# A change to a kernel

A Trainium2 kernel in raw Bass. Each change is traced through the code before it is run; then its result is given, and at the end why.

## The inputs

From the reference program:

~~~python
kernel_name = 'mk_recurrent_d1_jaxref_r8_e7a584'
_drawn_inputs = setup_inputs
def setup_inputs(seed: int=0):
    np.random.seed(seed)
    _w = jnp.asarray
    def _L0_attn_setup():
        import jax, jax.numpy as jnp
        import numpy as np
        DIM = 512
        N_HEADS = 32
        HEAD_DIM = DIM // N_HEADS
        key = jax.random.key(seed)
        k0, k1, k2, k3, k4 = jax.random.split(key, 5)
        B, T = (2, 256)
        x = jax.random.normal(k0, (B, T, DIM), dtype=jnp.float32)
        s = 1.0 / np.sqrt(DIM)
        wq = jax.random.normal(k1, (DIM, DIM), dtype=jnp.float32) * s
        wk = jax.random.normal(k2, (DIM, HEAD_DIM), dtype=jnp.float32) * s
        wv = jax.random.normal(k3, (DIM, HEAD_DIM), dtype=jnp.float32) * s
        wo = jax.random.normal(k4, (DIM, DIM), dtype=jnp.float32) * s
        return {'x': x, 'wq': wq, 'wk': wk, 'wv': wv, 'wo': wo}
    _L0_attn_in = _L0_attn_setup()
    def _L0_ffn_setup():
        import jax, jax.numpy as jnp
        import numpy as np
        THRESHOLD = 3.0
        def _ste_quant_rows(a):
            scale = jnp.max(jnp.abs(a), axis=-1, keepdims=True) / 127.0
            scale = jnp.maximum(scale, 1e-08)
            q = jnp.clip(jnp.round(a / scale), -127.0, 127.0) * scale
            return a + jax.lax.stop_gradient(q - a)
        def _linear8bit(x, W, b):
            col_max = jnp.max(jnp.abs(x), axis=tuple(range(x.ndim - 1)))
            outlier = col_max > THRESHOLD
            x_in = jnp.where(outlier, 0.0, x)
            x_out = jnp.where(outlier, x, 0.0)
            y = _ste_quant_rows(x_in) @ _ste_quant_rows(W).T
            y = y + x_out @ W.T + b
            return y
        key = jax.random.key(seed)
        k1, k2, k3, k4, k5 = jax.random.split(key, 5)
        dim1, dim2 = (512, 2048)
        x = jax.random.normal(k1, (4, 256, dim1), dtype=jnp.float32)
        W1 = jax.random.normal(k2, (dim2, dim1), dtype=jnp.float32) * 0.02
        b1 = jax.random.normal(k3, (dim2,), dtype=jnp.float32) * 0.01
        W2 = jax.random.normal(k4, (dim1, dim2), dtype=jnp.float32) * 0.02
        b2 = jax.random.normal(k5, (dim1,), dtype=jnp.float32) * 0.01
        return {'x': x, 'W1': W1, 'b1': b1, 'W2': W2, 'b2': b2}
    _L0_ffn_in = _L0_ffn_setup()
    _d = {'L0_attn_x': _L0_attn_in['x'], 'L0_attn_wq': _L0_attn_in['wq'], 'L0_attn_wk': _L0_attn_in['wk'], 'L0_attn_wv': _L0_attn_in['wv'], 'L0_attn_wo': _L0_attn_in['wo'], 'L0_ffn_W1': _L0_ffn_in['W1'], 'L0_ffn_b1': _L0_ffn_in['b1'], 'L0_ffn_W2': _L0_ffn_in['W2'], 'L0_ffn_b2': _L0_ffn_in['b2']}
    _x0 = _d['L0_attn_x']
    _d['L0_attn_x'] = jax.random.normal(jax.random.fold_in(jax.random.key(seed), 1), (4, 512, 512), dtype=_x0.dtype)
    del _x0
    return _d
def setup_inputs(seed=0):
    import zlib
    import numpy as np
    out = dict(_drawn_inputs(seed))
    spreads = {}
    factors = {'L0_ffn_b1': 64.0, 'L0_ffn_b2': 62.185}
    for name, (base, spread) in spreads.items():
        noise = np.random.default_rng([zlib.crc32(name.encode()), seed]).standard_normal(out[name].shape)
        drawn = base * np.exp(spread * noise) if base else spread * noise
        out[name] = jnp.asarray(drawn.astype(out[name].dtype))
    for name, factor in factors.items():
        out[name] = (out[name] * factor).astype(out[name].dtype)
    return out
~~~

## The kernel

This version passes the check below. Parts that the changes do not touch are left out, as marked.

~~~python
from contextlib import ExitStack
import concourse.bass as bass
from concourse import mybir
ALU = mybir.AluOpType
ACT = mybir.ActivationFunctionType
AX_X = mybir.AxisListType.X
F32 = mybir.dt.float32
F32R = mybir.dt.float32r
BF16 = mybir.dt.bfloat16
P = 128
BANK = 512
LN_EPS = 1e-5
# ... lines 13 to 17 left out
def block_layernorm_attention_ffn(nc, x, wq, wk, wv, wo, W1, b1, W2, b2, out):
    B, T, D = x.shape
# ... lines 20 to 22 left out
    N = B * T
    KT = D // P
    NT = N // P
    QT = T // P
    FT = F // P
# ... lines 28 to 30 left out
    assert T == BANK and D == BANK and HD == 16 and H * HD == D
# ... lines 32 to 36 left out
    SPILL = 7
    h_d = nc.dram_tensor("h_scratch", (SPILL, P, N), F32, kind="Internal").ap()
    w2t_d = nc.dram_tensor("w2t_scratch", (FT, P, D), F32, kind="Internal").ap()
    with ExitStack() as whole:
# ... lines 41 to 45 left out
        ps = whole.enter_context(nc.psum_tensor("ps", [P, 8, BANK], F32))
# ... lines 47 to 67 left out
        def fill_spare(i):
            spare = slice(6 * HD, P)
# ... lines 70 to 80 left out
        xth = [sp_(f"xth{i}", [P, KT, BANK], F32R) for i in range(2)]
        xtl = [sp_(f"xtl{i}", [P, KT, BANK], F32R) for i in range(2)]
# ... lines 83 to 120 left out
        def stack_queries(sp, u):
            b, f = divmod(u, KT)
            tok = slice(T * b, T * (b + 1))
            for hp in range(NPAIR):
                src = slice(2 * HD * hp, 2 * HD * (hp + 1))
# ... lines 126 to 140 left out
        def rows_of(g):
            return slice(QT * (g % 2), QT * (g % 2 + 1))
        with nc.Block() as block:
# ... lines 144 to 231 left out
            def _(act):
# ... lines 233 to 236 left out
                def high(use, dst):
                    n = a_at[use]
                    act.wait_ge(s_pa, n + 1)
                    nc.scalar.copy(dst, ps[:, n % 8, :]).then_inc(s_pah, 1)
                deviation(0)
                act.wait_ge(s_wload["wkv"], 16 * 7)
                nc.scalar.copy(wkvh[:, :, :], wkv_in[:, :, :]).then_inc(s_wh, 1)
                act.wait_ge(s_wload["wq"], 16)
                nc.scalar.copy(wqh[:, :, :], wq_in).then_inc(s_wh, 1)
                for kind, g, k in a_order:
# ... lines 247 to 252 left out
                    if kind == "kv":
# ... lines 254 to 257 left out
                        nc.scalar.copy(kvf, ps[:, n % 8, :])
                        nc.scalar.copy(kvh.bitcast(F32R), ps[:, n % 8, :]).then_inc(s_pah, 1)
                    if kind == "q":
                        high(("q", g, k), big_h[:, k, T * g:T * (g + 1)])
                    if kind == "b1":
                        act.wait_ge(s_wload["wo"], 16)
                        nc.scalar.copy(woh[:, :, :], wo_in).then_inc(s_wh, 1)
            @block.vector
            def _(dve):
# ... lines 267 to 271 left out
                def layernorm(g):
                    r = slice(QT * g, QT * (g + 1))
# ... lines 274 to 357 left out
            def _(pe):
# ... lines 359 to 372 left out
                for kind, g, k in a_order:
# ... lines 374 to 388 left out
                    if kind == "q":
                        if g == 0 and k == 0:
                            pe.wait_ge(s_wl, 2)
                        c = slice(P * k, P * (k + 1))
# ... lines 393 to 413 left out
        NP_ = NPAIR * sum(T - P * k for k in range(QT))
        probs = [sa(f"probs{p}", [P, NP_]) for p in range(2)]
        P_OFF = [NPAIR * sum(T - P * j for j in range(k)) for k in range(QT)]
# ... lines 417 to 499 left out
        def projected(g, after=0):
# ... lines 501 to 512 left out
        def tail_tile(g, after=0):
# ... lines 514 to 531 left out
        with nc.Block() as block:
            def evict(act, b, j):
# ... lines 534 to 538 left out
                nc.scalar.copy(projected_rows(i), ps[:, bank_of(("o", b, j)), :]).then_inc(s_ob, 1)
# ... lines 540 to 650 left out
            def _(act):
                for g in range(STEPS):
# ... lines 653 to 665 left out
                    if u >= 0:
                        act.wait_ge(s_d2, 3 * (u + 1))
                        nc.scalar.copy(attended(big_h, u),
# ... lines 669 to 673 left out
                    if maximized(g, MAX_AT + 1) >= 0:
# ... lines 675 to 679 left out
                        nc.scalar.copy(mhl[:, :], ps[0:2 * HPF, MISCB, :]).then_inc(s_mh, 1)
# ... lines 681 to 684 left out
                    if i >= 0:
                        act.wait_ge(s_tt, i + 1)
                        nc.scalar.copy(big_h[:, :, P * i:P * (i + 1)],
# ... lines 688 to 774 left out
            def _(pe):
                def max_piece(u, c):
# ... lines 777 to 785 left out
                    for qt, own, p0, npar in PIECES[m]:
                        rows = slice(0, P if own else 6 * HD)
                        keys = slice(P * qt, P * qt + P) if own else slice(0, P * qt)
# ... lines 789 to 831 left out
                def project(b, j, k):
# ... lines 833 to 838 left out
                    c = slice(P * j, P * (j + 1))
# ... lines 840 to 861 left out
                            pv(unit_at(g, at), p, group)
                    if maximized(g, MAX_AT) >= 0:
                        maxima(maximized(g, MAX_AT))
                    if projected(g)[0] >= 0:
                        project(*projected(g))
                    i = tail_tile(g)
                    if i >= 0:
                        pe.wait_ge(s_tr[i % 2], 16 * (i // 2 + 1))
                        if i < NMAX:
                            pe.wait_ge(s_red, CH * U)
                        else:
                            pe.wait_ge(s_xlo, i - NMAX + 1)
                        for k in range(KT):
                            last = nc.tensor.transpose(ps[:, MAXB[i % NMAX], P * k:P * (k + 1)],
                                                       tail_rows[:, i % 2, P * k:P * (k + 1)], ident[:, :])
                        last.then_inc(s_tt, 1)
        attn_ctx.close()
        ffn = ExitStack()
        sf = sb_in(ffn)
        ON = FT - SPILL
        h_on = sf("h_on", [P, ON, N])
        absmax = sf("absmax", [P, N])
        w2_scale = sf("w2_scale", [P, KT])
        magic2 = sf("magic2", [P, FT])
        am2 = sf("am2", [P, NT])
        h_scale = sf("h_scale", [P, NT])
        h_rec = sf("h_rec", [P, NT])
        w1n_0 = sf("w1n0", [P, D])
        w2n = sf("w2n", [P, F])
        habs = sf("habs", [P, N])
        one = ExitStack()
        s1 = sb_in(one)
        NC = N // BANK
        xe = [ob[:, i, :] for i in range(2)]
        w1n = [w1n_0, s1("w1n1", [P, D])]
        w1t = [w1t_0, s1("w1t_second", [P, D])]
        w1h = [s1(f"w1h{i}", [P, KT, P], F32R) for i in range(2)]
        w1l = [s1(f"w1l{i}", [P, KT, P], F32R) for i in range(2)]
# ... lines 900 to 905 stand in the diff
        s_w2n = sem("w2_loaded")
        s_w2st = sem("w2_scale_step")
        s_w2s = sem("w2_scaled")
        s_aux = sem("aux_full")
        s_w1hi = sem("w1_high")
        s_w1lo = sem("w1_low")
        s_w2ev = sem("w2_evicted")
        s_w2st_d = [sem(f"w2_stored{i}") for i in range(2)]
        s_hb = sem("h_full")
        s_he = sem("h_evicted")
        s_hst = [sem(f"h_stored{i}") for i in range(2)]
        s_cm = sem("feature_max_step")
        s_c2 = sem("feature_magic_ready")
        s_ab = sem("h_abs_ready")
        s_acc = sem("absmax_step")
        s_t2 = sem("absmax_transposed")
        def w2_chunk(f):
            return 1 if f else NC - 1
        def late_x(f, c):
            return range(EARLY + 2 * c - 2, EARLY + 2 * c) if f == 0 and c in (1, 2) else ()
        aux = [("w1", 0)]
        for f in range(FT):
            for c in range(NC):
                aux += [("x", i) for i in late_x(f, c)]
                if c == w2_chunk(f):
                    aux.append(("w2", f))
                if c == 2 and f + 1 < FT:
                    aux.append(("w1", f + 1))
        aux_at = {use: n for n, use in enumerate(aux)}
        one.close()
        two = ExitStack()
        s2 = sb_in(two)
        HALF = N // 2
        rec_row, w2_row = w2n, w1n_0
        b2_row = s2("b2_row", [P, D])
        hq = [habs[:, HALF * i:HALF * (i + 1)] for i in range(2)]
        hl_ = [s2(f"hload{i}", [P, HALF]) for i in range(2)]
        w2f = [ob[:, i, :] for i in range(2)]
# ... lines 944 to 947 left out
        RB = KT
        hqh = [big_h[:, i, 0:HALF] for i in range(RB)]
        hql = [big_l[:, i, 0:HALF] for i in range(RB)]
        w2h = [big_h[:, i, HALF:HALF + D] for i in range(RB)]
        w2l = [big_l[:, i, HALF:HALF + D] for i in range(RB)]
        HT = HALF // P
        ab4 = absmax[:, :].rearrange("p (i d) -> p i d", i=4)
        yb = [ab4[:, i, :] for i in range(4)] + [yb2[:, i, :] for i in range(4)]
        assert len(yb) == HT
        ORDER = list(range(SPILL, FT)) + list(range(SPILL))
        M2 = 2 * FT
        loads = [m for m in range(M2) if ORDER[m % FT] < SPILL]
        load_at = {m: n for n, m in enumerate(loads)}
        s_b2 = sem("b2_loaded")
        s_sc = sem("token_scale_step")
        s_bc = sem("broadcast_full")
        s_rr = sem("broadcast_evicted")
        s_rm2 = sem("first_rows_scaled")
        s_r1 = sem("first_rows_rounded")
        s_r2 = sem("first_rows_high")
        s_r3 = sem("first_rows_low")
        s_w2f = [sem(f"w2f_loaded{i}") for i in range(2)]
        s_hl = [sem(f"hload_loaded{i}") for i in range(2)]
        s_q1 = sem("h_scaled")
        s_q2 = sem("h_rounded")
        s_q3 = sem("h_high")
        s_q4 = sem("h_low")
        s_v2 = sem("w2_rounded")
        s_v3 = sem("w2_high2")
        s_v4 = sem("w2_low2")
        s_mm = sem("round_multiplied")
        s_sum = sem("sums_complete")
        s_y1 = sem("y_scaled")
        s_y2 = sem("y_biased")
        s_y3 = sem("y_biased_by_vector")
        s_g = sem("gate_ready")
        s_sol = [sem(f"attended_loaded{i}") for i in range(LB)]
        s_late = [sem(f"late_rows_loaded{i}") for i in range(HT)]
        s_gz = sem("gated")
        s_z = sem("residual_added")
# ... lines 988 to 994 stand in the diff
            return h_on[:, i - HT, 0:D], h_on[:, i - HT, D:2 * D]
        def round_multiplied(engine, m):
            hf, kk = divmod(m, FT)
            if kk == FT - 1:
                engine.wait_ge(s_sum, HT * (hf + 1))
            else:
                engine.wait_ge(s_mm, (FT - 1) * hf + kk + 1)
        with nc.Block() as block:
            def abs_h(act, f):
                act.wait_ge(s_c2, 2 * (f + 1))
                if f:
                    act.wait_ge(s_acc, f + 1)
                nc.scalar.activation(habs[:, :], h_tile(f), ACT.Abs, scale=inl2[:, f:f + 1]).then_inc(s_ab, 1)
            def h_tile(f):
                return hs[f % 2][:, :] if f < SPILL else h_on[:, f - SPILL, :]
            @block.sync
            def _(sp):
                def load_x(i):
                    if i < EARLY + 2:
                        sp.wait_ge(s_obs[(i - EARLY) % 2], 16 * (NT // 2 - 1))
                    else:
                        sp.wait_ge(s_aux, aux_at[("x", i - 2)] + 1)
                    sp.dma_start(xe[(i - EARLY) % 2], xe_d[P * i:P * (i + 1), :]).then_inc(s_xel[(i - EARLY) % 2], 16)
                def load_w1(f):
# ... lines 1019 to 1024 stand in the diff
                load_w1(2)
                sp.dma_start(w2n[:, :], W2[0:P, :]).then_inc(s_w2n, 16)
                for i in range(EARLY + 2, NT):
                    load_x(i)
# ... lines 1029 to 1034 stand in the diff
                                 w2e[f % 2][:, :].rearrange("p (q o) -> p q o", q=KT)).then_inc(s_w2st_d[f % 2], 16)
                    if part == KT - 1 and j + 1 < KT:
                        sp.dma_start(w2n[:, :], W2[P * (j + 1):P * (j + 2), :]).then_inc(s_w2n, 16)
                    if f < SPILL:
                        sp.wait_ge(s_he, NC * (f + 1))
                        sp.dma_start(h_d[f, :, :], hs[f % 2][:, :]).then_inc(s_hst[f % 2], 16)
# ... lines 1041 to 1050 stand in the diff
                    if n >= 2:
                        sp.wait_ge(s_q1, loads[n - 2])
                    sp.dma_start(hl_[n % 2][:, :], h_d[ORDER[kk], :, HALF * hf:HALF * (hf + 1)]
                                 ).then_inc(s_hl[n % 2], 16)
                def load_last(i):
                    if LB <= i < HT:
                        sp.wait_ge(s_z, i - LB + 1)
                    if i == HT:
                        sp.wait_ge(s_q1, FT + ON - 1)
                    loaded = s_sol[i % LB] if i < HT else s_late[i - HT]
                    so_to, x_to = partners(i)
                    sp.dma_start(so_to, so_d[P * i:P * (i + 1), :]).then_inc(loaded, 16)
                    sp.dma_start(x_to, x_rows[P * i:P * (i + 1), :]).then_inc(loaded, 16)
# ... lines 1064 to 1073 stand in the diff
                for i in range(2):
                    sp.wait_ge(s_obs[i], 16 * (NT // 2 - 1))
                for i in range(LB):
                    load_last(i)
                for m in range(M2):
                    if m in load_at and load_at[m] + 2 < len(loads):
                        load_h(load_at[m] + 2)
                    if m + 2 < M2:
                        load_w2(m + 2)
                    i = m - FT - 4
                    if 0 <= i < HT:
                        store(i)
                        if i + LB < HT:
                            load_last(i + LB)
                    if FT + ON <= m:
                        for i in range(HT + (m - FT - ON) * HT // SPILL, HT + (m - FT - ON + 1) * HT // SPILL):
                            load_last(i)
                for i in range(HT, NT):
                    store(i)
                for i in range(HT):
                    sp.wait_ge(s_out[i], 16 * NT // HT)
            @block.gpsimd
            def _(pool):
                nc.gpsimd.memset(absmax[:, :], 0.0).then_inc(s_acc, 1)
                def round_w1(f):
                    pool.wait_ge(s_w1m, f + 1)
                    nc.gpsimd.tensor_tensor(w1t[f % 2][:, :], w1t[f % 2][:, :], magic_row[:, :],
                                            ALU.subtract).then_inc(s_w1r, 1)
                for f in range(FT):
                    if f + 1 < FT:
                        round_w1(f + 1)
                pool.wait_ge(s_b2, 16)
                def bias(i):
                    pool.wait_ge(s_y1, i + 1)
                    nc.gpsimd.tensor_tensor(yb[i % HT], yb[i % HT], b2_row[:, :], ALU.add).then_inc(s_y2, 1)
                def residual(i):
                    pool.wait_ge(s_gz, i + 1)
                    nc.gpsimd.tensor_tensor(yb[i % HT], yb[i % HT], partners(i)[1],
                                            ALU.add).then_inc(s_z, 1)
                for i in range(NT):
                    if i not in BIAS_BY_DVE:
                        bias(i)
                    if i % HT:
                        residual(i - 1)
                    if i % HT == HT - 1:
# ... lines 1119 to 1124 stand in the diff
                    if f >= 2:
                        act.wait_ge(s_hb, NC * (f - 1))
                    nc.scalar.copy(w1h[f % 2][:, :, :].rearrange("p k f -> p (k f)"),
                                   ps[:, 4 + n % 4, :]).then_inc(s_w1hi, 1)
                def high_x(i):
                    n = aux_at[("x", i)]
                    act.wait_ge(s_aux, n + 1)
                    nc.scalar.copy(big_h[:, :, P * i:P * (i + 1)],
                                   ps[:, 4 + n % 4, :].rearrange("p (k t) -> p k t", k=KT)).then_inc(s_xh, 1)
                high_w1(0)
                for f in range(FT):
                    for c in range(NC):
                        for i in late_x(f, c):
                            high_x(i)
                        if c == w2_chunk(f):
                            n = aux_at[("w2", f)]
                            act.wait_ge(s_aux, n + 1)
                            if f >= 2:
                                act.wait_ge(s_w2st_d[f % 2], 16 * (f // 2))
                            nc.scalar.copy(w2e[f % 2][:, :], ps[:, 4 + n % 4, :]).then_inc(s_w2ev, 1)
                        act.wait_ge(s_hb, NC * f + c + 1)
                        if c == 0 and 2 <= f < SPILL:
                            act.wait_ge(s_hst[f % 2], 16 * (f // 2))
                            act.wait_ge(s_cm, f - 1)
                        nc.scalar.activation(h_tile(f)[:, BANK * c:BANK * (c + 1)], ps[:, c, :], ACT.Identity,
                                             bias=b1_col[:, f:f + 1], scale=w1_scale[:, f:f + 1]).then_inc(s_he, 1)
                        if c == (0 if f == FT - 1 else 1) and f:
                            abs_h(act, f - 1)
                        if c == 2 and f + 1 < FT:
                            high_w1(f + 1)
# ... lines 1155 to 1188 stand in the diff
                        silu(m - FT - 2)
                for i in range(HT, NT):
                    silu(i)
            @block.vector
            def _(dve):
                def scale_w1(f):
                    dve.wait_ge(s_w1n[f % 2], 16 * (f // 2 + 1))
                    nc.vector.tensor_reduce(cst[:, 0:1], w1n[f % 2][:, :], AX_X, ALU.max,
                                            apply_absolute_value=True).then_inc(s_w1st, 1)
                    dve.wait_ge(s_w1st, 3 * f + 1)
                    nc.vector.tensor_scalar(w1_scale[:, f:f + 1], cst[:, 0:1], 1.0 / QMAX, SCALE_MIN, ALU.mult,
                                            ALU.max).then_inc(s_w1st, 1)
                    dve.wait_ge(s_w1st, 3 * f + 2)
                    nc.vector.reciprocal(cst[:, 1:2], w1_scale[:, f:f + 1]).then_inc(s_w1st, 1)
                    dve.wait_ge(s_w1st, 3 * f + 3)
                    if f >= 2:
                        dve.wait_ge(s_aux, aux_at[("w1", f - 2)] + 1)
                    nc.vector.scalar_tensor_tensor(out=w1t[f % 2][:, :], in0=w1n[f % 2][:, :], scalar=cst[:, 1:2],
                                                   in1=magic_row[:, :], op0=ALU.mult, op1=ALU.add).then_inc(s_w1m, 1)
                def low_w1(f):
                    n = aux_at[("w1", f)]
                    dve.wait_ge(s_w1hi, f + 1)
                    nc.vector.tensor_tensor(w1l[f % 2][:, :, :].rearrange("p k f -> p (k f)"), ps[:, 4 + n % 4, :],
                                            w1h[f % 2][:, :, :].rearrange("p k f -> p (k f)").bitcast(F32),
                                            ALU.subtract).then_inc(s_w1lo, 1)
                def low_x(i):
                    n = aux_at[("x", i)]
                    dve.wait_ge(s_xh, i + 1)
                    nc.vector.tensor_tensor(big_l[:, :, P * i:P * (i + 1)],
                                            ps[:, 4 + n % 4, :].rearrange("p (k t) -> p k t", k=KT),
                                            big_h[:, :, P * i:P * (i + 1)].bitcast(F32),
                                            ALU.subtract).then_inc(s_xlo, 1)
                def scale_w2(j):
                    dve.wait_ge(s_w2n, 16 * (j + 1))
                    nc.vector.tensor_reduce(cst[:, 2:3], w2n[:, :], AX_X, ALU.max,
                                            apply_absolute_value=True).then_inc(s_w2st, 1)
                    dve.wait_ge(s_w2st, 3 * j + 1)
                    nc.vector.tensor_scalar(w2_scale[:, j:j + 1], cst[:, 2:3], 1.0 / QMAX, SCALE_MIN, ALU.mult,
# ... lines 1227 to 1231 left out
                def feature_max(f):
                    dve.wait_ge(s_he, NC * (f + 1))
                    nc.vector.tensor_reduce(inl2[:, f:f + 1], h_tile(f), AX_X, ALU.max,
                                            apply_absolute_value=True).then_inc(s_cm, 1)
                    dve.wait_ge(s_cm, f + 1)
                    nc.vector.tensor_scalar(magic2[:, f:f + 1], inl2[:, f:f + 1], THRESHOLD, MAGIC, ALU.is_le,
                                            ALU.mult).then_inc(s_c2, 1)
                    nc.vector.tensor_scalar(inl2[:, f:f + 1], inl2[:, f:f + 1], THRESHOLD, None,
                                            ALU.is_le).then_inc(s_c2, 1)
                def accumulate_max(f):
                    dve.wait_ge(s_ab, f + 1)
                    dve.wait_ge(s_acc, f + 1)
                    nc.vector.tensor_tensor(absmax[:, :], absmax[:, :], habs[:, :], ALU.max).then_inc(s_acc, 1)
                def token_scales(g):
                    r = slice(QT * g, QT * (g + 1))
                    dve.wait_ge(s_t2, g + 1)
                    nc.vector.tensor_reduce(am2[:, r], ps[:, 4 + g, :].rearrange("p (j f) -> p j f", j=QT), AX_X,
                                            ALU.max).then_inc(s_sc, 1)
                    dve.wait_ge(s_sc, 3 * g + 1)
                    nc.vector.tensor_scalar(h_scale[:, r], am2[:, r], 1.0 / QMAX, SCALE_MIN, ALU.mult,
                                            ALU.max).then_inc(s_sc, 1)
                    dve.wait_ge(s_sc, 3 * g + 2)
                    nc.vector.reciprocal(h_rec[:, r], h_scale[:, r]).then_inc(s_sc, 1)
                def quantize_w2(m):
                    f = ORDER[m % FT]
                    dve.wait_ge(s_w2f[m % 2], 16 * (m // 2 + 1))
                    if m >= 2:
                        dve.wait_ge(s_v4, m - 1)
                    nc.vector.tensor_scalar(w2f[m % 2], w2f[m % 2], magic2[:, f:f + 1],
                                            magic2[:, f:f + 1], ALU.add, ALU.subtract).then_inc(s_v2, 1)
                def quantize_h(m):
                    hf, kk = divmod(m, FT)
                    f = ORDER[kk]
                    t = slice(HALF * hf, HALF * (hf + 1))
# ... lines 1266 to 1271 left out
                    if m == FT:
                        dve.wait_ge(s_rr, NC + 1)
                    if m == 2:
                        dve.wait_ge(s_r3, NC // 2)
                    if m > 2:
                        dve.wait_ge(s_q4, m - 2)
                    nc.vector.tensor_tensor(hq[m % 2], src, rec_row[:, t], ALU.mult).then_inc(s_q1, 1)
                    dve.wait_ge(s_q1, m)
                    nc.vector.tensor_scalar(hq[m % 2], hq[m % 2], magic2[:, f:f + 1],
                                            magic2[:, f:f + 1], ALU.add, ALU.subtract).then_inc(s_q2, 1)
                def low_w2(m):
                    dve.wait_ge(s_v3, m + 1)
                    nc.vector.tensor_tensor(w2l[m % RB], w2f[m % 2], w2h[m % RB].bitcast(F32),
                                            ALU.subtract).then_inc(s_v4, 1)
                def low_h(m):
                    dve.wait_ge(s_q3, m)
                    nc.vector.tensor_tensor(hql[m % RB], hq[m % 2], hqh[m % RB].bitcast(F32),
                                            ALU.subtract).then_inc(s_q4, 1)
                def scale_rows(c):
                    dve.wait_ge(s_rr, c + 2)
                    r = slice(BANK * c, BANK * (c + 1))
                    nc.vector.tensor_tensor(hq[0][:, r], h_on[:, 0, r], rec_row[:, r], ALU.mult).then_inc(s_rm2, 1)
                def round_rows(c):
                    dve.wait_ge(s_rm2, c + 1)
                    r = slice(BANK * c, BANK * (c + 1))
                    nc.vector.tensor_scalar(hq[0][:, r], hq[0][:, r], magic2[:, SPILL:SPILL + 1],
                                            magic2[:, SPILL:SPILL + 1], ALU.add, ALU.subtract).then_inc(s_r1, 1)
                def low_rows(c):
                    dve.wait_ge(s_r2, c + 1)
                    r = slice(BANK * c, BANK * (c + 1))
                    nc.vector.tensor_tensor(hql[0][:, r], hq[0][:, r], hqh[0][:, r].bitcast(F32),
                                            ALU.subtract).then_inc(s_r3, 1)
                def take(i):
                    if i == 0:
                        dve.wait_ge(s_rr, NC + 1)
                    dve.wait_ge(s_sum, i + 1)
                    if i >= HT:
                        dve.wait_ge(s_out[i % HT], 16)
                    nc.vector.scalar_tensor_tensor(out=yb[i % HT], in0=ps[:, i % HT, :],
                                                   scalar=h_scale[:, i:i + 1], in1=w2_row[:, :],
                                                   op0=ALU.mult, op1=ALU.mult).then_inc(s_y1, 1)
                def add_bias(i):
                    dve.wait_ge(s_y1, i + 1)
                    nc.vector.tensor_tensor(yb[i % HT], yb[i % HT], b2_row[:, :], ALU.add).then_inc(s_y3, 1)
                def gate(i):
                    dve.wait_ge(s_g, i + 1)
                    if i < HT:
                        dve.wait_ge(s_sol[i % LB], 32 * (i // LB + 1))
                    else:
                        dve.wait_ge(s_late[i - HT], 32)
                    nc.vector.tensor_tensor(yb[i % HT], yb[i % HT], partners(i)[0],
                                            ALU.mult).then_inc(s_gz, 1)
                low_w1(0)
                scale_w1(1)
                scale_w2(0)
                for f in range(FT):
                    if f == 0:
                        for i in range(EARLY, NT):
                            low_x(i)
                    if f:
                        feature_max(f - 1)
                    if f + 2 < FT:
                        scale_w1(f + 2)
                    if f + 1 < FT:
                        low_w1(f + 1)
                    if f % KT == KT - 1 and f + 1 < FT:
                        scale_w2((f + 1) // KT)
                    if f:
                        accumulate_max(f - 1)
                f = FT - 1
# ... lines 1342 to 1349 stand in the diff
                                            ALU.max, apply_absolute_value=True).then_inc(s_cm, 1)
                dve.wait_ge(s_cm, f + NC)
                nc.vector.tensor_reduce(inl2[:, f:f + 1], cmax[:, :], AX_X, ALU.max).then_inc(s_cm, 1)
                dve.wait_ge(s_cm, f + NC + 1)
                nc.vector.tensor_scalar(magic2[:, f:f + 1], inl2[:, f:f + 1], THRESHOLD, MAGIC, ALU.is_le,
                                        ALU.mult).then_inc(s_c2, 1)
                nc.vector.tensor_scalar(inl2[:, f:f + 1], inl2[:, f:f + 1], THRESHOLD, None,
                                        ALU.is_le).then_inc(s_c2, 1)
# ... lines 1358 to 1384 stand in the diff
                            take(i)
                    if 0 <= m - FT - 3 < HT:
                        gate(m - FT - 3)
                dve.wait_ge(s_b2, 16)
                take(HT)
                for i in range(HT + 1, NT):
                    take(i)
                    if i in BIAS_BY_DVE:
                        add_bias(i)
                    if i > HT + 1:
                        gate(i - 2)
                gate(NT - 2)
                gate(NT - 1)
            @block.tensor
            def _(pe):
                def aux_bank(use):
                    n = aux_at[use]
                    if n >= 4:
                        kind, i = aux[n - 4]
                        pe.wait_ge({"x": s_xlo, "w1": s_w1lo, "w2": s_w2ev}[kind], i + 1)
                    return ps[:, 4 + n % 4, :]
                def transpose_x(i):
                    dst = aux_bank(("x", i))
                    pe.wait_ge(s_xel[(i - EARLY) % 2], 16 * ((i - EARLY) // 2 + 1))
                    for k in range(KT):
                        last = nc.tensor.transpose(dst[:, P * k:P * (k + 1)], xe[(i - EARLY) % 2][:, P * k:P * (k + 1)],
                                                   ident[:, :])
                    last.then_inc(s_aux, 1)
                def transpose_w1(f):
                    dst = aux_bank(("w1", f))
                    pe.wait_ge(s_w1r, f + 1)
                    for k in range(KT):
                        last = nc.tensor.transpose(dst[:, P * k:P * (k + 1)], w1t[f % 2][:, P * k:P * (k + 1)],
                                                   ident[:, :])
                    last.then_inc(s_aux, 1)
                def transpose_w2(f):
                    j, part = divmod(f, KT)
                    dst = aux_bank(("w2", f))
                    pe.wait_ge(s_w2s, j + 1)
                    for q in range(KT):
                        c = P * (KT * part + q)
                        last = nc.tensor.transpose(dst[:, P * q:P * (q + 1)], w2n[:, c:c + P], ident[:, :])
                    last.then_inc(s_aux, 1)
                def spread(src, bank):
                    for j in range(QT):
                        last = nc.tensor.matmul(ps[:, bank, P * j:P * (j + 1)], src[:, j:j + 1].broadcast_to([P, P]),
                                                ident[:, :], start=True, stop=True)
                    last.then_inc(s_bc, 1)
                transpose_w1(0)
                for f in range(FT):
                    pe.wait_ge(s_w1lo, f + 1)
                    for c in range(NC):
                        for i in late_x(f, c):
                            transpose_x(i)
                        if c == w2_chunk(f):
                            transpose_w2(f)
                        if c == 2 and f + 1 < FT:
                            transpose_w1(f + 1)
                        if f == 0:
                            pe.wait_ge(s_xlo, QT * (c + 1))
                        if f:
                            pe.wait_ge(s_he, NC * (f - 1) + c + 1)
                        t = slice(BANK * c, BANK * (c + 1))
                        dst = ps[:, c, :]
                        for k in range(KT):
                            nc.tensor.matmul(dst, w1h[f % 2][:, k, :], big_h[:, k, t], start=(k == 0), stop=False)
                            nc.tensor.matmul(dst, w1h[f % 2][:, k, :], big_l[:, k, t], start=False, stop=False)
                            last = nc.tensor.matmul(dst, w1l[f % 2][:, k, :], big_h[:, k, t], start=False,
                                                    stop=(k == KT - 1))
                        last.then_inc(s_hb, 1)
                pe.wait_ge(s_he, NC * FT)
# ... lines 1456 to 1467 stand in the diff
                    nc.tensor.matmul(ps[:, i, :], hqh[m % RB][:, t], w2h[m % RB], start=(kk == 0), stop=False)
                    nc.tensor.matmul(ps[:, i, :], hqh[m % RB][:, t], w2l[m % RB], start=False, stop=False)
                    return nc.tensor.matmul(ps[:, i, :], hql[m % RB][:, t], w2h[m % RB], start=False,
                                            stop=(kk == FT - 1))
                def ready(m):
                    pe.wait_ge(s_v4, m + 1)
                    pe.wait_ge(s_q4, m)
                def spread_scales(g):
                    pe.wait_ge(s_sc, 3 * g + 3)
# ... lines 1477 to 1489 stand in the diff
                    elif i >= QT:
                        pe.wait_ge(s_sc, 3 * (i - QT) + 1)
                    last = multiply(0, i)
                last.then_inc(s_mm, 1)
                for m in range(1, M2 - TOGETHER):
                    hf, kk = divmod(m, FT)
                    ready(m)
                    for i in range(HT):
                        if hf and kk == 0:
                            pe.wait_ge(s_y1, i + 1)
                        last = multiply(m, i)
                        if kk == FT - 1:
                            last.then_inc(s_sum, 1)
                    if kk < FT - 1:
                        last.then_inc(s_mm, 1)
                for n in range(HT + AHEAD * (TOGETHER - 1)):
                    for r in range(TOGETHER):
                        m, i = M2 - TOGETHER + r, n - AHEAD * r
                        if i == 0:
                            ready(m)
                        if 0 <= i < HT:
                            last = multiply(m, i)
                            if r == TOGETHER - 1:
                                last.then_inc(s_sum, 1)
        two.close()
        ffn.close()
_INS = ["L0_attn_x", "L0_attn_wq", "L0_attn_wk", "L0_attn_wv", "L0_attn_wo", "L0_ffn_W1", "L0_ffn_b1",
        "L0_ffn_W2", "L0_ffn_b2"]
_OUTS = [((4, 512, 512), "float32")]
def kernel(**inputs):
    import numpy as _np
    import concourse.bacc as _bacc
    from concourse import mybir as _mybir
    from concourse.bass_utils import run_bass_kernel_spmd as _run
    nc = _bacc.Bacc("TRN2", target_bir_lowering=False, num_devices=1)
    arrays, args = {}, []
    for name in _INS:
        a = _np.ascontiguousarray(inputs[name])
# ... lines 1528 to 1536 left out
~~~

## The check

Each version is built for the chip and then run in the instruction-level simulator with its race detector on. The run must end, and the outputs must be finite and agree with the reference within bounds. A version can fail by a data race, a semaphore race, a deadlock, NaN or inf, wrong values, a read of memory that it has not written, or a refusal by the build. The simulator fills memory that was never written with NaN and refuses most reads of bytes that still belong to an earlier tile. The race detector takes semaphore waits and drains, with what follows from them, as order. Queue order serves between TensorE's matmuls and transposes, except in the row-tile case below; on another engine it does not order a compute instruction's write after an earlier compute instruction's read, whatever the distance. It also counts as data races, when nothing orders them, two engines on one PSUM bank and 32-partition quadrant, reads included; two matmuls from different row tiles of one tiling mode into one bank and quadrant; and two Pool instructions in which different Q7 cores both read or both write the same 16 partitions, the cores being counted from each operand's start partition. A wait on an engine's compute instruction covers its earlier compute instructions. Most reads of SBUF or PSUM bytes last written under another tensor's name are refused, padding included.

## Change 1, to the kernel above

~~~diff
--- before.py
+++ after.py
@@ -900,6 +900,7 @@
         w2e = [s1(f"w2e{i}", [P, D]) for i in range(2)]
         hs = [s1(f"hs{i}", [P, N]) for i in range(2)]
         cst = s1("cst", [P, 4])
+        last_abs = hs[0]
         inl2 = s1("inl2", [P, FT])
         cmax = s1("cmax", [P, NC])
         s_xel = [sem(f"xe_loaded{i}") for i in range(2)]
@@ -988,7 +989,7 @@
         s_out = [sem(f"out_stored{i}") for i in range(HT)]
         BIAS_BY_DVE = (HT + 1, HT + 3, HT + 5, HT + 6, HT + 7)
         TOGETHER, AHEAD = 3, 1
-        REC_BANK = (0, 1, 4, 5)
+        REC_BANK = (0, 1, 6, 7)
         def partners(i):
             if i < HT:
                 return sob[i % LB][:, :], xb[i % LB][:, :]
@@ -1019,6 +1020,10 @@
                     if f >= 2:
                         sp.wait_ge(s_w1m, f - 1)
                     sp.dma_start(w1n[f % 2][:, :], W1[P * f:P * (f + 1), :]).then_inc(s_w1n[f % 2], 16)
+                def load_w2(m):
+                    if m >= 2:
+                        sp.wait_ge(s_v4, m - 1)
+                    sp.dma_start(w2f[m % 2], w2t_d[ORDER[m % FT], :, :]).then_inc(s_w2f[m % 2], 16)
                 load_x(EARLY)
                 load_x(EARLY + 1)
                 load_w1(1)
@@ -1029,6 +1034,10 @@
                 for f in range(FT):
                     if f + 3 < FT:
                         load_w1(f + 3)
+                    if f == FT - 1:
+                        for i in range(2):
+                            sp.wait_ge(s_w2st_d[1 - i], 16 * (FT // 2 - 1 + i))
+                            load_w2(i)
                     j, part = divmod(f, KT)
                     sp.wait_ge(s_w2ev, f + 1)
                     sp.dma_start(w2t_d[KT * part:KT * (part + 1), :, P * j:P * (j + 1)].rearrange("q p o -> p q o"),
@@ -1041,10 +1050,6 @@
                 for i in range(2):
                     sp.wait_ge(s_w2st_d[i], 16 * FT // 2)
                     sp.wait_ge(s_hst[i], 16 * ((SPILL + 1 - i) // 2))
-                def load_w2(m):
-                    if m >= 2:
-                        sp.wait_ge(s_v4, m - 1)
-                    sp.dma_start(w2f[m % 2], w2t_d[ORDER[m % FT], :, :]).then_inc(s_w2f[m % 2], 16)
                 def load_h(n):
                     m = loads[n]
                     hf, kk = divmod(m, FT)
@@ -1064,10 +1069,9 @@
                 def store(i):
                     sp.wait_ge(s_z, i + 1)
                     sp.dma_start(out_rows[P * i:P * (i + 1), :], yb[i % HT]).then_inc(s_out[i % HT], 16)
-                load_w2(0)
-                load_w2(1)
                 sp.wait_ge(s_hb, NC * FT)
                 sp.wait_ge(s_he, NC * FT)
+                sp.wait_ge(s_acc, FT + NC + 1)
                 load_h(0)
                 load_h(1)
                 sp.dma_start(b2_row[:, :], b2.rearrange("(o n) -> o n", o=1).broadcast_to([P, D])).then_inc(s_b2, 16)
@@ -1119,6 +1123,18 @@
                         residual(i)
             @block.scalar
             def _(act):
+                def silu(i):
+                    done = sum(j in BIAS_BY_DVE for j in range(i + 1))
+                    if i in BIAS_BY_DVE:
+                        act.wait_ge(s_y3, done)
+                    else:
+                        act.wait_ge(s_y2, i + 1 - done)
+                    nc.scalar.activation(yb[i % HT], yb[i % HT], ACT.Silu).then_inc(s_g, 1)
+                def high_w2(m):
+                    act.wait_ge(s_v2, m + 1)
+                    if m >= RB:
+                        round_multiplied(act, m - RB)
+                    nc.scalar.copy(w2h[m % RB], w2f[m % 2]).then_inc(s_v3, 1)
                 def high_w1(f):
                     n = aux_at[("w1", f)]
                     act.wait_ge(s_aux, n + 1)
@@ -1155,34 +1171,29 @@
                         if f == FT - 1:
                             t = slice(BANK * c, BANK * (c + 1))
                             act.wait_ge(s_he, NC * f + c + 1)
-                            if c == 0:
-                                act.wait_ge(s_acc, f + 1)
-                            nc.scalar.activation(habs[:, t], h_tile(f)[:, t], ACT.Abs).then_inc(s_ab, 1)
-                def silu(i):
-                    done = sum(j in BIAS_BY_DVE for j in range(i + 1))
-                    if i in BIAS_BY_DVE:
-                        act.wait_ge(s_y3, done)
-                    else:
-                        act.wait_ge(s_y2, i + 1 - done)
-                    nc.scalar.activation(yb[i % HT], yb[i % HT], ACT.Silu).then_inc(s_g, 1)
-                def high_w2(m):
-                    act.wait_ge(s_v2, m + 1)
-                    if m >= RB:
-                        round_multiplied(act, m - RB)
-                    nc.scalar.copy(w2h[m % RB], w2f[m % 2]).then_inc(s_v3, 1)
+                            if c == NC - 1:
+                                high_w2(0)
+                            nc.scalar.activation(last_abs[:, t], h_tile(f)[:, t], ACT.Abs).then_inc(s_ab, 1)
                 act.wait_ge(s_bc, 1)
                 nc.scalar.copy(w2_row[:, :], ps[:, 0, :]).then_inc(s_rr, 1)
-                high_w2(0)
-                for g in range(NC):
+                def copy_rec(g):
                     act.wait_ge(s_bc, g + 2)
                     nc.scalar.copy(rec_row[:, BANK * g:BANK * (g + 1)], ps[:, REC_BANK[g], :]).then_inc(s_rr, 1)
-                    if g < NC // 2:
-                        r = slice(BANK * g, BANK * (g + 1))
-                        act.wait_ge(s_r1, g + 1)
-                        nc.scalar.copy(hqh[0][:, r], hq[0][:, r]).then_inc(s_r2, 1)
+                def high_rows(c):
+                    r = slice(BANK * c, BANK * (c + 1))
+                    act.wait_ge(s_r1, c + 1)
+                    nc.scalar.copy(hqh[0][:, r], hq[0][:, r]).then_inc(s_r2, 1)
+                high_w2(1)
+                copy_rec(0)
+                copy_rec(1)
+                high_rows(0)
+                high_rows(1)
+                copy_rec(2)
+                copy_rec(3)
                 for m in range(M2):
+                    if m > 1:
+                        high_w2(m)
                     if m:
-                        high_w2(m)
                         act.wait_ge(s_q2, m)
                         nc.scalar.copy(hqh[m % RB], hq[m % 2]).then_inc(s_q3, 1)
                     if 0 <= m - FT - 2 < HT:
@@ -1342,8 +1353,10 @@
                 def take_last(c):
                     t = slice(BANK * c, BANK * (c + 1))
                     dve.wait_ge(s_ab, f + c + 1)
-                    nc.vector.scalar_tensor_tensor(out=absmax[:, t], in0=habs[:, t], scalar=inl2[:, f:f + 1],
+                    nc.vector.scalar_tensor_tensor(out=absmax[:, t], in0=last_abs[:, t], scalar=inl2[:, f:f + 1],
                                                    in1=absmax[:, t], op0=ALU.mult, op1=ALU.max).then_inc(s_acc, 1)
+                quantize_w2(0)
+                quantize_w2(1)
                 for c in range(NC):
                     dve.wait_ge(s_he, NC * f + c + 1)
                     nc.vector.tensor_reduce(cmax[:, c:c + 1], h_tile(f)[:, BANK * c:BANK * (c + 1)], AX_X,
@@ -1358,27 +1371,29 @@
                 dve.wait_ge(s_c2, 2 * (f + 1))
                 dve.wait_ge(s_acc, f + 1)
                 take_last(0)
+                low_w2(0)
+                token_scales(0)
                 take_last(1)
-                quantize_w2(0)
                 take_last(2)
-                token_scales(0)
-                take_last(3)
                 token_scales(1)
-                low_w2(0)
                 scale_rows(0)
                 round_rows(0)
                 scale_rows(1)
                 low_rows(0)
                 round_rows(1)
+                take_last(3)
                 token_scales(2)
                 low_rows(1)
                 token_scales(3)
+                low_w2(1)
                 for m in range(M2):
                     if m + 1 < M2:
                         quantize_h(m + 1)
-                        quantize_w2(m + 1)
+                        if m:
+                            quantize_w2(m + 1)
+                    if m > 1:
+                        low_w2(m)
                     if m:
-                        low_w2(m)
                         low_h(m)
                     if m == FT:
                         for i in range(HT):
@@ -1456,12 +1471,13 @@
                 spread(w2_scale, 0)
                 for kind, i in aux[-4:]:
                     pe.wait_ge({"x": s_xlo, "w1": s_w1lo, "w2": s_w2ev}[kind], i + 1)
-                for c in range(NC):
+                def transpose_max(c):
                     pe.wait_ge(s_acc, FT + c + 1)
                     for j in range(QT):
                         t = BANK * c + P * j
                         last = nc.tensor.transpose(ps[:, 4 + c, P * j:P * (j + 1)], absmax[:, t:t + P], ident[:, :])
                     last.then_inc(s_t2, 1)
+                transpose_max(0)
                 def multiply(m, i):
                     kk = m % FT
                     t = slice(P * i, P * (i + 1))
@@ -1477,13 +1493,18 @@
                     spread(h_rec[:, QT * g:QT * (g + 1)], REC_BANK[g])
                 pe.wait_ge(s_rr, 1)
                 spread_scales(0)
+                transpose_max(1)
+                transpose_max(2)
                 spread_scales(1)
                 pe.wait_ge(s_v4, 1)
                 for i in range(HT):
                     if i % QT == 0:
                         pe.wait_ge(s_r3, i // QT + 1)
+                    if i == QT - 1:
+                        transpose_max(3)
                     if i == QT:
                         spread_scales(2)
+                    if i == QT + 1:
                         spread_scales(3)
                     if i in REC_BANK:
                         pe.wait_ge(s_rr, REC_BANK.index(i) + 2)
~~~

### Trace

1. Hunks in order.
 - `last_abs = hs[0]` gives a second name to a phase-one SBUF tile.
 - `REC_BANK` goes from (0, 1, 4, 5) to (0, 1, 6, 7).
 - `load_w2` is defined earlier on SP. At f == 15, `load_w2(0)` and `load_w2(1)` are issued behind waits on `s_w2st_d`.
 - The old definition and the two old calls go. Before `load_h(0)` comes a new `sp.wait_ge(s_acc, FT + NC + 1)`.
 - ACT: `silu` and `high_w2` move up, `high_w2(0)` runs at f=15, c=3, the last Abs goes to `last_abs`, and `copy_rec`/`high_rows` are reordered. The ACT wait on `s_acc` is removed.
 - DVE: `take_last` reads `last_abs`; `quantize_w2(0)`, `quantize_w2(1)`, `low_w2` and `token_scales` are reordered.
 - PE: the four max transposes become `transpose_max(c)`, interleaved with the spreads and the first `multiply` round.

2. Sizes: N=2048, KT=4, NT=16, QT=4, FT=16, NC=4, HALF=1024, HT=8, RB=4, M2=32, SPILL=7.

3. Early w2 loads: are the rows complete in DRAM? Store f fills `w2t_d[KT*part:KT*(part+1)]` with part = f % 4. `ORDER[0]` is 7, in part 1, so stores 1, 5, 9, 13, all odd. The wait for i=0 is `s_w2st_d[1]` at 16*7 = 112, which is the seven odd stores 1 to 13. `ORDER[1]` is 8, part 2, stores 2, 6, 10, 14; the wait is `s_w2st_d[0]` at 128, the eight even stores. Both are exact totals at that point, because store 15 is issued afterwards. Closed.

4. Destination of those loads: `w2f[i]` is `ob[:, i, :]`, the same bytes as `xe[i]`, with no renaming of the tensor. The x transposes belong to f=0, and SP has passed `s_w2ev >= 15` by then, which PE reaches only afterwards. Closed.

5. `high_w2(0)` writes `big_h[:, 0, 1024:1536]`, which PE reads as x for c=2. ACT calls it at f=15, c=3 after `act.wait_ge(s_hb, NC * f + c + 1)` = 64, so every W1 matmul is complete. `low_w2(0)` writes `big_l` after `s_v3`, so it inherits that order. DVE reaches `quantize_w2(0)` before any part of the cmax loop, and its load depends only on store 14, so this circle does not lock: ACT gets `s_v2 >= 1`.

6. `last_abs` against earlier users of `hs[0]`. The last h tile there is f=6. `feature_max(6)` and `abs_h(6)` are covered through `s_c2`, and through `s_ab` then `s_acc` in the later `abs_h` calls. The DRAM store of f=6 reads it too, raising `s_hst[0]` to 64. Does ACT wait for that? Its last such wait is 48, at f=6. At f=14, however, ACT waits `s_w2st_d[0] >= 112`, which covers store 12, a later SP DMA over 128 partitions. The Trainium skill (DMA page) says that the semaphore write lands after every earlier write from that SDMA engine, but that completion is not FIFO in general because k may differ. Here both have 128 as the slowest dimension, so k=16 for both and the later full count implies the earlier store's data landed. The chip is ordered; whether the race detector credits it is not settled by the printed lines. This stays a possible fault.

7. PSUM banks. `transpose_max(0..3)` use banks 4 to 7. `spread_scales(2)` now writes bank 6, read by `token_scales(2)`, after `s_sc >= 9`; `spread_scales(3)` writes bank 7 after `s_sc >= 12`. Both follow their readers. For i=4 and 5, `multiply` takes the `elif i >= QT` wait, `s_sc` 1 and 4, after the reads of banks 4 and 5. For i=6 and 7 it waits `s_rr` 4 and 5, the copies out of banks 6 and 7. Closed.

8. Does the interleave lock? `token_scales(2)` needs `s_t2 >= 3`, issued by PE before the first multiply. `low_rows(1)` follows it and gives `s_r3 = 2` for i=4. `token_scales(3)` needs `transpose_max(3)`, issued at i=3, which needs `take_last(3)`, placed on DVE before `token_scales(2)`. ACT's `copy_rec(2)` needs `s_bc` 4 from the spread at i=4, and ACT has only `high_rows` before it. No cycle there.

9. The new SP wait: what value can `s_acc` reach? `FT + NC + 1` = 21. Increments:
 - Pool: `nc.gpsimd.memset(absmax[:, :], 0.0).then_inc(s_acc, 1)`, one.
 - DVE loop: `if f: accumulate_max(f - 1)` for f = 1..15, that is tiles 0 to 14, fifteen. Total 16.
 - `take_last(0)` to `take_last(3)`, one each. Total 20.
 
 The other waits agree. `take_last` begins after `dve.wait_ge(s_acc, f + 1)` = 16. `transpose_max(c)` waits `FT + c + 1`, that is 17, 18, 19, 20, one for each piece. So piece 3 is complete at 20 = FT + NC, and 21 asks for one increment more.

10. Could another increment exist? The printed bodies of the Block for this phase show none; the omitted lines 1227 to 1231 are the tail of `scale_w2`, and 1266 to 1271 lie inside `quantize_h`. `scale_w2` ends before the loop's later trips, so an increment there would make the exact counts in `accumulate_max` and `transpose_max` pass early. The printed waits are tight only for 20.

11. Consequence. SP stands at `sp.wait_ge(s_acc, 21)` after 20 arrive. Behind it are `load_h(0)`, the `b2_row` load and the m loop with `load_w2(2)`. DVE at m=1 calls `quantize_w2(2)`, which waits `s_w2f[0] >= 32`; only `load_w2(2)` raises that from 16. ACT's `high_w2(2)` waits `s_v2 >= 3`, and PE's `ready(2)` waits `s_v4 >= 3`. Pool waits `s_b2 >= 16`. Every engine is waiting, and none can add to `s_acc`. This happens on every schedule.

12. Remaining place: `scale_rows` writes `hq[0]`, half of `habs`. The last reader is `accumulate_max(14)`, and DVE has waited `s_acc >= 16` since. Removing ACT's wait is harmless to `habs`, which it no longer writes there. Closed.

13. Weighing: the `hs[0]` store of step 6 is only a possible race, and is ordered by later full-width DMA completions on the chip. The `s_acc` target of 21 against a total of 20 is certain. The forecast is a hang, with SP stuck ahead of `load_h(0)`.

Verdict before the run: it deadlocks (chance of passing: 4 in 100).

### Result

The version deadlocked.

~~~text
DeadlockException: Deadlock detected!
simulate(): machine quiescent with 44 timeline(s) still parked — deadlock:
  core 0 I-7232: parked on SemWait { wait: SyncWait { sync_type: semaphore, id: 199, ant_name: Some("absmax_step"), wait_mode: sem_ge_imm, wait_value: Some(21), wait_reg: None }, receive_overhead_ns: 0 }
  core 0 I-7433: parked on SemWait { wait: SyncWait { sync_type: semaphore, id: 201, ant_name: Some("b2_loaded"), wait_mode: sem_ge_imm, wait_value: Some(16), wait_reg: None }, receive_overhead_ns: 8 }
  core 0 I-7800: parked on SemWait { wait: SyncWait { sync_type: semaphore, id: 217, ant_name: Some("w2_rounded"), wait_mode: sem_ge_imm, wait_value: Some(3), wait_reg: None }, receive_overhead_ns: 8 }
  core 0 I-8382: parked on SemWait { wait: SyncWait { sync_type: semaphore, id: 209, ant_name: Some("w2f_loaded0"), wait_mode: sem_ge_imm, wait_value: Some(32), wait_reg: None }, receive_overhead_ns: 11 }
  core 0 I-9971: parked on SemWait { wait: SyncWait { sync_type: semaphore, id: 216, ant_name: Some("h_low"), wait_mode: sem_ge_imm, wait_value: Some(1), wait_reg: None }, receive_overhead_ns: 29 }
[cut]
~~~

## Trying a fix

Steps 9 to 11 found this fault. `absmax_step`, wait value 21, is SP's `s_acc` wait against a total of 20; `b2_loaded`, `w2_rounded` and `w2f_loaded0` are Pool, ACT and DVE. `h_low` at 1 is PE in `ready(1)`, not `ready(2)`: `low_h(1)` stands behind `quantize_w2(2)`. The list is cut.

~~~diff
--- before.py
+++ after.py
@@ -1072,5 +1072,5 @@
                 sp.wait_ge(s_hb, NC * FT)
                 sp.wait_ge(s_he, NC * FT)
-                sp.wait_ge(s_acc, FT + NC + 1)
+                sp.wait_ge(s_acc, FT + NC)
                 load_h(0)
                 load_h(1)
~~~

The total of 20 arrives with `take_last(3)`, the last reader of `last_abs`, so the wait still guards the reused bytes and now ends. `take_last(3)` needs nothing that SP issues after the wait, so no circle remains. The risk is a fault hidden behind the hang; as for the `hs[0]` store of step 6, the later stores counted by `s_w2st_d[0]` use the same rings, whose later writes follow its reads. That makes a pass likely. Chance of passing: 88 in 100.

The patched version passed the check.

The run confirms that a target of 20 ends the hang and that no race or wrong value lay behind it in the simulator; the patched version was not run on a chip. The patch cures the fault and gives up nothing of the change: the early w2 loads, `last_abs` and the interleaved transposes stay. It does not prove the order of the `hs[0]` store apart from the rest of the version.

## Why change 1 failed

The deciding rule is arithmetic in the code: a wait above the total of its increments cannot end.

Before the change SP had no `s_acc` wait here, and the last Abs went to `habs`, not to the phase-one tile `hs[0]`. The wait belongs to the new use of that tile and needs only the last read of it. A chip would hang on the target of 21 as well, since no instruction supplies the missing increment.

The trace in hindsight. The forecast was right, and steps 9 to 11 decided it by the true cause.

Step 11 is false in "PE's `ready(2)` waits `s_v4 >= 3`". PE stops earlier, in `ready(1)`.

Step 5 is false in "its load depends only on store 14". `load_w2(0)` waits `s_w2st_d[1]` at 112, the odd stores through 13. The finding that this circle does not lock stands.

Step 8 is false in "ACT has only `high_rows` before it": `high_w2(1)`, `copy_rec(0)` and `copy_rec(1)` also precede `copy_rec(2)`. The finding of no cycle stands.

Step 10 reasoned about left-out lines; the hang at 21 and the pass at 20 bear it out. The patched version keeps the code that step 6 doubted, and its run was accepted, so the race detector reported no race there; that settles nothing about a chip.

To carry over. When a change adds a wait on an existing counting semaphore, add up every increment by hand, initial memset and loop trips included, and compare the total with the new target and with the neighbouring waits on that semaphore.
